# A change to a kernel

A Trainium2 kernel in raw Bass. Each change is traced through the code before it is run; then its result is given, and at the end why.

## The inputs

From the reference program:

~~~python
kernel_name = 'mk_decoder_preln_d1_seqx_r4_5b5f86'
~~~

The reference program's inputs, by name, type and shape:

~~~text
x: float32 [16, 256, 512]
ctx_2048: float32 [16, 256, 512]
itok_BxS_0_1023: int32 [16, 256]
L0_attn_W_lat: float32 [512, 128]
L0_attn_b_lat: float32 [128]
L0_attn_W_d: float32 [512, 2048]
L0_attn_b_d: float32 [2048]
L0_attn_W_proj: float32 [2048, 512]
L0_attn_b_proj: float32 [512]
L0_xattn_W_kvc: float32 [512, 128]
L0_xattn_W_dq: float32 [512, 192]
L0_xattn_W_uq: float32 [192, 2048]
L0_xattn_W_qr: float32 [192, 1024]
L0_xattn_W_uk: float32 [128, 2048]
L0_xattn_W_kr: float32 [128, 64]
L0_xattn_W_uv: float32 [128, 2048]
L0_xattn_W_o: float32 [2048, 512]
L0_ffn_gate_w: float32 [512, 7]
L0_ffn_expert_bias: float32 [7]
L0_ffn_shared_w1: float32 [1, 512, 512]
L0_ffn_shared_w2: float32 [1, 256, 512]
L0_ffn_routed_w1: float32 [7, 512, 512]
L0_ffn_routed_w2: float32 [7, 256, 512]
~~~

## The kernel

This version passes the check below. Parts that the changes do not touch are left out, as marked.

~~~python
import math
from contextlib import ExitStack
import concourse.bass as bass
from concourse import mybir
F32 = mybir.dt.float32
F32R = mybir.dt.float32r
BF16 = mybir.dt.bfloat16
I32 = mybir.dt.int32
U32 = mybir.dt.uint32
ALU = mybir.AluOpType
ACT = mybir.ActivationFunctionType
AX = mybir.AxisListType
P = 128
B, S, D = 16, 256, 512
# ... lines 15 to 19 left out
R = 64
# ... lines 21 to 23 left out
NT = B * ST
E, EP = 7, 8
F = 256
FC = F // P
TOP_K = 2
CAP = B * S // E
CT = -(-CAP // P)
SLOTS = CT * P
ROWS = E * SLOTS
DX = D + EP
# ... lines 34 to 36 left out
SEED = 2
# ... lines 38 to 44 left out
        if (per, k) not in self.known:
# ... lines 46 to 60 left out
    def done(self, per=1, k=0):
# ... lines 62 to 73 left out
class LayerNorm:
    PIECES = ST + 5 + ST
    def __init__(self, v, xt, stats, small, chain, at, step, out=None, tiles=ST):
        self.tiles = tiles
        self.v, self.xt, self.stats, self.chain, self.at, self.step = v, xt, stats, chain, at, step
# ... lines 79 to 81 left out
    def link(self, ins):
        self.links += 1
        ins.then_inc(self.chain, 1)
        self.v.wait_ge(self.chain, self.at(self.links))
    def moments(self, t):
        last = self.v.bn_stats(self.stats[:, t, 0:6], self.xt[:, t, :])
# ... lines 88 to 124 left out
def self_attention(nc, x, w_lat, b_lat, w_d, b_d, w_proj, b_proj, causal, ident_in, x1, raw, prefetch):
# ... lines 126 to 128 left out
    with ExitStack() as ctx:
        sems = []
        def sb(name, shape, dt=F32):
            return ctx.enter_context(nc.sbuf_tensor("a_" + name, shape, dt))
        def pb(name, shape):
            return ctx.enter_context(nc.psum_tensor("a_" + name, shape, F32))
        def sem(name):
            sems.append(ctx.enter_context(nc.semaphore("a_" + name)))
            return sems[-1]
# ... lines 138 to 148 left out
        ident = sb("ident", [P, P])
# ... lines 150 to 163 left out
        def flat(a):
# ... lines 165 to 167 left out
        x_ps = [pb(f"x_ps{n}", [P, 512]) for n in range(2)]
# ... lines 169 to 171 left out
        const_in = sem("const_in")
# ... lines 173 to 197 left out
        def split_lo(eng, n):
            _, hi, lo, width = pieces[n]
# ... lines 200 to 242 left out
        def _(act):
            def split(first, last):
                for n in range(first, last):
                    _, hi, _, width = pieces[n]
# ... lines 247 to 269 left out
            def exps(unit, h):
                act.wait_ge(s_masked, unit.done(h))
                n = h % 2
                act.activation(pr[n][:, 0:P], pr[n][:, 0:P], ACT.Exp, bias=top[n][:, 0:1], scale=-1.0,
                               accum_out=rsum[n][:, 0:1])
                act.activation(pr[n][:, P:PK], pr[n][:, P:PK], ACT.Exp, bias=top[n][:, 1:2], scale=-1.0,
                               accum_out=rsum[n][:, 1:2]).then_inc(p_exp, 1)
# ... lines 277 to 330 left out
        def _(v):
# ... lines 332 to 355 left out
            def masked(unit, h):
# ... lines 357 to 360 left out
                v.tensor_tensor_reduce(out=pr[n][:, P:PK], in0=s_ps[:, P:PK], in1=mask[:, P:PK], scale=-scale,
                                       scalar=3e38, op0=ALU.add, op1=ALU.min,
                                       accum_out=top[n][:, 1:2]).then_inc(s_masked, 1)
# ... lines 364 to 461 left out
        def _(pe):
# ... lines 463 to 465 left out
            def transposed_norm(batch):
                pe.wait_ge(xn_ready, batch.done(1, 1))
                for c in range(DC):
                    for t in range(ST):
                        at = (c % 2) * S + t * P
# ... lines 471 to 479 left out
            def latent_rows(batch):
                for n in range(2):
                    for t in range(ST):
                        at = n * S + t * P
# ... lines 484 to 582 left out
def cross_attention(nc, x1, ctx_t, seg_cols, w_kvc, w_dq, w_qr, kr_uv, w_o, trig, rot_cs, key_ids, ident_in, x2,
                    raw, r_uq, r_uk, r_uv, up_in, uv_in):
    scale = 1.0 / math.sqrt(L + R)
    with ExitStack() as outer:
        def osb(name, shape, dt=F32):
            return outer.enter_context(nc.sbuf_tensor("b_" + name, shape, dt))
# ... lines 589 to 599 left out
        ident, swap = osb("ident", [P, P]), osb("swap", [P, P], F32R)
# ... lines 601 to 607 left out
        with ExitStack() as ctx:
            sems = []
            def sb(name, shape, dt=F32):
                return ctx.enter_context(nc.sbuf_tensor("bw_" + name, shape, dt))
            def sem(name):
                sems.append(ctx.enter_context(nc.semaphore("bw_" + name)))
                return sems[-1]
# ... lines 615 to 703 left out
        with ExitStack() as ctx:
            sems = []
            def sb(name, shape, dt=F32):
                return ctx.enter_context(nc.sbuf_tensor("b_" + name, shape, dt))
            def pb(name, shape):
                return ctx.enter_context(nc.psum_tensor("b_" + name, shape, F32))
            def sem(name):
                sems.append(ctx.enter_context(nc.semaphore("b_" + name)))
                return sems[-1]
# ... lines 713 to 736 left out
            qa_ps, qr_ps, s_ps, t_ps, z_ps, x_ps = (pb(n, [P, 512]) for n in ("qa_ps", "qr_ps", "s_ps", "t_ps", "z_ps",
# ... lines 738 to 742 left out
            def flat(a):
# ... lines 744 to 1060 left out
            def _(g):
# ... lines 1062 to 1070 left out
                def make_mask(batch, n, col=None, moved=None):
# ... lines 1072 to 1080 left out
                    elif stage == 1:
                        g.wait_ge(distance, batch.done(ST, t + 1))
                        g.tensor_tensor(part, part, part, ALU.mult).then_inc(squared, 1)
# ... lines 1084 to 1088 left out
                def rotated(pair, j):
                    g.wait_ge(qr_out, pair.done(j))
                    g.tensor_tensor(qp[1][:], qplain[:], qp[0][:].bitcast(F32), ALU.subtract).then_inc(qp_lo, 1)
                    g.tensor_tensor(qcos[:], qplain[:], kcos[:], ALU.mult).then_inc(cos_done, 1)
                    g.wait_ge(cos_done, pair.done(j))
                    g.wait_ge(sin_done, pair.done(j))
                    g.tensor_tensor(qrot[:], qcos[:], qsin[:], ALU.add).then_inc(qr_rot, 1)
# ... lines 1096 to 1115 left out
            def _(pe):
                for s in (qa_mm, qr_mm, swap_mm, s_mm, t_mm, z_mm, o_mm):
                    pe.sem_inc(s, SEED)
                def norm_t(batch, n):
# ... lines 1120 to 1122 left out
                    for c in range(2):
                        for t in range(ST):
                            at = c * S + t * P
# ... lines 1126 to 1151 left out
                def latent_rows(batch):
                    pe.wait_ge(kr_sum, batch.done(1, 1))
                    for n in range(2):
                        for t in range(ST):
                            at = n * S + t * P
# ... lines 1157 to 1189 left out
                def probs_t(unit, h):
# ... lines 1191 to 1193 left out
                    for k in range(ST):
                        for t in range(ST):
                            at = k * S + t * P
# ... lines 1197 to 1238 left out
                with pe.Fori(0, B) as i:
                    val = Values(pe, i)
                    unit, pair, now, nxt = Unit(val), Pair(val), Batch(val, 0), Batch(val, 1)
                    for j in range(1, HP - 1):
# ... lines 1243 to 1249 left out
                        if j == 1:
                            pe.wait_ge(out_ready, now.done(1, SEED))
# ... lines 1252 to 1284 left out
                    projected(pair, H - 1, both)
                    probs_t(unit, H + 1)
                    scores(unit, pair, H + 2)
                    pe.wait_ge(kn_ready, nxt.done(1, 1))
# ... lines 1289 to 1295 stand in the diff
    PAIRS = NT // G // 2
    SPLIT_AT = 2
    with ExitStack() as ctx:
        sems = []
        def sb(name, shape, dt=F32):
            return ctx.enter_context(nc.sbuf_tensor("s_" + name, shape, dt))
        def pb(name, shape):
            return ctx.enter_context(nc.psum_tensor("s_ps_" + name, shape, F32))
        def sem(name):
            sems.append(ctx.enter_context(nc.semaphore("s_" + name)))
            return sems[-1]
        def parts(name, shape):
            return sb(name + "_hi", shape, F32R), sb(name + "_lo", shape, F32R)
        xn3, acc = sb("xn3", [P, NT, DX]), sb("acc", [P, NT, D])
        r1, r2 = xn3[:, NT - 8:NT - 4, 0:D], xn3[:, NT - 4:NT - 2, 0:D]
        w1p, w2p, wg = parts("w1", [P, DC, 2 * F]), parts("w2", [P, FC, D]), sb("wg", [P, DC, EP])
        zeros, eb = sb("zeros", [P, DX]), sb("eb", [P, EP])
        xs = sb("xs", [P, ST, D])
        stats, small = sb("stats", [P, G, 8]), [sb(f"small{n}", [P, 5, G]) for n in range(2)]
        tile_t = first.r1[:].rearrange("p c u n f -> p (c u n f)").rearrange("p (t c n) -> p t c n", t=G, c=DC)
        logit_t = [xs[0:EP, n, :] for n in range(2)]
        xt = parts("xt", [P, DC, S])
# ... lines 1318 to 1348 stand in the diff
        ln_chain, ln_ready, xn_ready = sem("ln_chain"), sem("ln_ready"), sem("xn_ready")
        wide_mm, wide_out = sem("wide_mm"), sem("wide_out")
        tile_mm, tile_out, logit_mm, logits_out, aff_ready = (sem("tile_mm"), sem("tile_out"), sem("logit_mm"),
                                                              sem("logits_out"), sem("aff_ready"))
        xs_ready, xt_mm, xt_hi, xt_lo = sem("xs_ready"), sem("xt_mm"), sem("xt_hi"), sem("xt_lo")
        gate_mm, up_mm = sem("gate_mm"), sem("up_mm")
# ... lines 1355 to 1362 stand in the diff
        x2_tiles = x2.rearrange("b (t p) c -> p (b t) c", p=P)
        ctx.callback(clear, nc, sems)
        block = ctx.enter_context(nc.Block())
        @block.sync
        def _(sp):
            sp.dma_start(acc[:, 0:G, :], x2_tiles[:, 0:G, :]).then_inc(x_in[0], 16)
            sp.dma_start(ident[:], ident_in).then_inc(gate_in, 16)
            sp.dma_start(wg[:], gate_w.rearrange("(c p) n -> p c n", p=P)).then_inc(gate_in, 16)
            sp.dma_start(acc[:, G:2 * G, :], x2_tiles[:, G:2 * G, :]).then_inc(x_in[1], 16)
            sp.dma_start(r1, w1.rearrange("(c p) n -> p c n", p=P)).then_inc(w_in, 16)
            sp.dma_start(r2, w2.rearrange("(c p) n -> p c n", p=P)).then_inc(w_in, 16)
            for dst, src in ((tri, low_tri), (base, slot_base.to_broadcast([P, EP])), (eb, bias.to_broadcast([P, EP]))):
                sp.dma_start(dst[:], src).then_inc(const_in, 16)
            sp.dma_start(ids[:, :, 0], token_ids).then_inc(ids_in, 16)
            with sp.Fori(0, PAIRS - 1) as i:
                val = Values(sp, i)
                arrived = val(16, 16)
                for n in range(2):
                    tiles = sp.snap((i * 2 + 2 + n) * G)
                    hold(sp, x_in[n], arrived, sp_step)
                    sp.dma_start(acc[:, bass.ds(tiles, G), :], x2_tiles[:, bass.ds(tiles, G), :]).then_inc(
                        x_in[n], 16)
            sp.wait_ge(zeroed, 1)
            for e in range(E):
                sp.dma_start(xg[e * SLOTS:(e + 1) * SLOTS, :].rearrange("(p t) d -> p t d", t=CT),
                             zeros[:].rearrange("p (o d) -> p o d", o=1).to_broadcast([P, CT, DX])).then_inc(
                                 cleared, 16)
            sp.wait_ge(wide_mm, NT // G)
# ... lines 1391 to 1393 left out
            def store(i):
                tile = sp.snap(i * ST)
                hold(sp, acc_ready, Values(sp, i)(1, 1 + SEED), sp_step)
                sp.dma_start(out_tiles[:, bass.ds(tile, ST), :], acc[:, bass.ds(tile, ST), :]).then_inc(stored, 16)
            with sp.Fori(0, B - 2) as i:
                store(i)
            sp.wait_ge(sent, 16 * 2 * NT)
            first.load(sp, slice(0, 1), 0)
            with sp.Fori(B - 2, B) as i:
                store(i)
            sp.wait_ge(cleared, 16 * E)
            sp.wait_ge(stored, 16 * B)
        @block.scalar
        def _(act):
            def gates(g):
                act.wait_ge(ln_ready, g + 1)
                rstd, shift = small[g % 2][:, 2, :], small[g % 2][:, 4, :]
                for t in range(G):
                    act.activation(xn3[:, g * G + t, 0:D], acc[:, g * G + t, :], ACT.Identity, bias=shift[:, t:t + 1],
                                   scale=rstd[:, t:t + 1]).then_inc(xn_ready, 1)
                if g:
                    wide_logits(g - 1)
                for t in range(G):
                    act.wait_ge(tile_mm, g * G + t + 1)
                    act.activation(tile_t[:, t, :, :].rearrange("p c t -> p (c t)"), tile_ps[t][:], ACT.Copy).then_inc(
                        tile_out, 1)
            def wide_logits(g):
                act.wait_ge(wide_mm, g + 1)
                act.activation(logit_t[g % 2], y_ps[g % 2][0:EP, :], ACT.Copy).then_inc(wide_out, 1)
            act.sem_inc(xn_ready, 2 * G)
            for g in range(2 * SPLIT_AT):
                gates(g)
# ... lines 1426 to 1433 stand in the diff
            act.wait_ge(logit_mm, NT // G)
            act.activation(xs[:], xn3[:, 0:ST, 0:D], ACT.Copy).then_inc(xs_ready, 1)
            act.wait_ge(logits_out, 1)
            act.activation(aff[:], logits[:], ACT.Sigmoid).then_inc(aff_ready, 1)
            def rows(i, shift, batch):
                act.wait_ge(xt_mm, batch.done(2, 0))
                tile = bass.ds(act.snap(((i + shift) % B) * ST), ST)
                act.activation(xs[:], xn3[:, tile, 0:D], ACT.Copy).then_inc(xs_ready, 1)
            def norm_t(batch, n):
                act.wait_ge(xt_mm, batch.done(2, n + 1))
                act.activation(xt[0][:, 2 * n:2 * n + 2, :].rearrange("p c t -> p (c t)"), x_ps[:],
                               ACT.Copy).then_inc(xt_hi, 1)
            def batch_of(i):
                val = Values(act, i)
                now, nxt = Batch(val, 0), Batch(val, 1)
                for n in range(FC):
# ... lines 1450 to 1456 left out
                    act.wait_ge(gated, now.done(FC, n + 1))
                    act.activation(gt[n][0][:], gate[n][:], ACT.Copy).then_inc(gt_hi, 1)
                norm_t(nxt, 1)
            norm_t(Batch(Values(act), 0), 0)
# ... lines 1461 to 1467 stand in the diff
            with act.Fori(SEARCHED, B) as i:
                batch_of(i)
        @block.vector
        def _(v):
            v.memset(zeros[:, 0:D + E], 0.0)
            v.memset(zeros[:, D + E:DX], NOWHERE).then_inc(zeroed, 1)
            for s in (ln_chain, acc_ready, search):
                v.sem_inc(s, SEED)
            def norm_of(i):
                val = Values(v, i)
                for n in range(2):
                    tiles = v.snap((i * 2 + n) * G)
                    hold(v, x_in[n], val(16, 16), v_step)
                    norm = LayerNorm(v, acc[:, bass.ds(tiles, G), :], stats, small[n], ln_chain,
                                     lambda k: val(2 * LN_LINKS, n * LN_LINKS + k + SEED), v_step, tiles=G)
                    for k in range(G):
                        norm.piece(k)
                    v.wait_ge(xn_ready, val(2 * G, (n + 1) * G))
                    for k in range(G, G + 5):
# ... lines 1487 to 1519 stand in the diff
                v.tensor_tensor(xt[1][:, half, :].rearrange("p c t -> p (c t)"), x_ps[:],
                                xt[0][:, half, :].rearrange("p c t -> p (c t)").bitcast(F32),
                                ALU.subtract).then_inc(xt_lo, 1)
# ... lines 1523 to 1544 stand in the diff
                v.tensor_tensor(gate[n][:], up_ps[n][:, 0:S], sil[n][:], ALU.mult).then_inc(gated, 1)
            def hidden_lo(now, n):
                v.wait_ge(gt_hi, now.done(FC, n + 1))
                v.tensor_tensor(gt[n][1][:], gate[n][:], gt[n][0][:].bitcast(F32), ALU.subtract).then_inc(gt_lo, 1)
# ... lines 1549 to 1572 stand in the diff
                tile = v.snap(i * ST)
                if searching:
                    try_bit(val, 0)
                hidden(now, 0)
                if searching:
# ... lines 1578 to 1589 left out
                for t in range(ST):
                    rows = acc[:, bass.ds(v.snap(tile + t), 1), :].rearrange("p o d -> p (o d)")
                    last = v.tensor_tensor(rows, y_ps[t][:], rows, ALU.add)
                last.then_inc(acc_ready, 1)
                if searching:
                    take_bit(val, 2)
# ... lines 1596 to 1641 stand in the diff
        @block.gpsimd
        def _(g):
            g.wait_ge(cleared, 16 * E)
            g.wait_ge(aff_kept, 1)
            g.wait_ge(routed, 1)
            for t in range(NT):
                for s in range(2):
                    g.indirect_dma_start(out=xg, out_offset=bass.IndirectOffsetOnAxis(slot_at[:, s, t:t + 1], 0),
                                         in_=xn3[:, t, :], in_offset=None, bounds_check=ROWS - 1,
                                         oob_is_err=False).then_inc(sent, 16)
            g.wait_ge(sent, 16 * 2 * NT)
        @block.tensor
        def _(pe):
            pe.wait_ge(gate_in, 32)
            def back(g):
                pe.wait_ge(wide_out, g + 1)
                for t in range(G):
                    at = (g * G + t) * EP
                    last = pe.transpose(count_ps[:, at:at + EP], logit_t[g % 2][:, t * P:(t + 1) * P],
                                        ident[0:EP, 0:EP])
                last.then_inc(logit_mm, 1)
            for g in range(NT // G):
                for t in range(G):
                    pe.wait_ge(xn_ready, (g + 2) * G + t + 1)
                    for c in range(DC):
                        last = pe.transpose(tile_ps[t][:, c * P:(c + 1) * P],
                                            xn3[:, g * G + t, c * P:(c + 1) * P], ident[:])
# ... lines 1669 to 1671 left out
                pe.wait_ge(tile_out, (g + 1) * G)
                for c in range(DC):
                    last = pe.matmul(y_ps[g % 2][0:EP, :], wg[:, c, :], tile_t[:, :, c, :], start=c == 0,
                                     stop=c == DC - 1)
                last.then_inc(wide_mm, 1)
            back(NT // G - 1)
            def norm_t(batch, n):
# ... lines 1679 to 1682 left out
                for c in range(2):
                    for t in range(ST):
                        where = c * S + t * P
                        last = pe.transpose(x_ps[:, where:where + P], xs[:, t, (2 * n + c) * P:(2 * n + c + 1) * P],
                                            ident[:])
# ... lines 1688 to 1695 stand in the diff
                pe.wait_ge(xt_lo, now.done(2, 2))
                for n in range(FC):
                    for bank, f, done in ((gate_ps[n], FC + n, gate_mm), (up_ps[n], n, up_mm)):
                        for c in range(DC):
                            last = product(pe, bank[:, 0:S], [w[:, c, f * P:(f + 1) * P] for w in w1p],
# ... lines 1701 to 1706 left out
                pe.wait_ge(acc_ready, now.done(1, SEED))
# ... lines 1708 to 1713 left out
                        norm_t(nxt, 1)
                last.then_inc(y_mm, 1)
                if searching:
                    count_tokens(val, 2)
# ... lines 1718 to 1736 stand in the diff
    def __init__(self, nc, ctx, w1, w2, xg):
        def sb(name, shape):
            return ctx.enter_context(nc.sbuf_tensor("e_" + name, shape, F32))
        self.r1, self.r2, self.xin = sb("r1", [P, DC, 2, FC, P]), sb("r2", [P, FC, D]), sb("xin", [P, CT, DX])
        self.w1_in, self.w2_in, self.x_in = (ctx.enter_context(nc.semaphore("e_" + n)) for n in ("w1_in", "w2_in",
                                                                                              "x_in"))
        self.w1, self.w2, self.xg = w1, w2, xg
# ... lines 1744 to 1751 left out
def routed_experts(nc, w1, w2, xg, out, first, ident):
# ... lines 1753 to 1755 left out
    with ExitStack() as ctx:
        sems = []
        def sb(name, shape, dt=F32):
            return ctx.enter_context(nc.sbuf_tensor("e_" + name, shape, dt))
        def pb(name, shape):
            return ctx.enter_context(nc.psum_tensor("e_ps_" + name, shape, F32))
        def sem(name):
            sems.append(ctx.enter_context(nc.semaphore("e_" + name)))
            return sems[-1]
# ... lines 1765 to 1767 left out
        w1p, w2p = [parts(f"w1_{n}", [P, DC, 2, P]) for n in range(FC)], parts("w2", [P, FC, D])
# ... lines 1769 to 1772 left out
        ysb = sb("ysb", [P, CT, D])
        meta_next, weight, token = sb("meta_next", [P, 2, CT]), sb("weight", [P, CT]), sb("token", [P, CT], U32)
        up_ps, gate_ps, x_ps, y_ps = ([pb(f"{name}{n}", [P, 512]) for n in range(2)] for name in ("up", "gt", "x", "y"))
# ... lines 1776 to 1787 left out
        def _(sp):
            with sp.Fori(0, E) as i:
                val = Values(sp, i)
                now = Batch(val, 0)
                nxt = sp.snap((i + 1) % E)
# ... lines 1793 to 1801 left out
        def _(act):
            act.sem_inc(y_out, SEED)
            def split1(batch, n, free):
# ... lines 1805 to 1807 left out
                act.activation(w1p[n][0][:], r1[:, :, :, n, :], ACT.Copy).then_inc(w1_hi, 1)
            def split2(batch, free):
# ... lines 1810 to 1812 left out
                act.activation(w2p[0][:], r2[:], ACT.Copy).then_inc(w2_hi, 1)
            def rows_t(batch, t):
                act.wait_ge(xt_mm, batch.done(CT, t + 1))
                act.activation(xt[0][:, :, t * P:(t + 1) * P], x_ps[t % 2][:].rearrange("p (c t) -> p c t", c=DC),
                               ACT.Copy).then_inc(xt_hi, 1)
# ... lines 1818 to 1820 left out
            def hidden(now, u):
                n, half = u // 2, u % 2
                act.wait_ge(gated, now.done(UNITS, u + 1 + SEED))
                act.activation(gt[0][:, n, half * HALF:(half + 1) * HALF], gate[u % 2][:], ACT.Copy).then_inc(gt_hi, 1)
            def output(now, t):
# ... lines 1826 to 1828 left out
                act.activation(ysb[:, t, :], y_ps[t % 2][:], ACT.Copy, scale=weight[:, t:t + 1]).then_inc(y_out, 1)
# ... lines 1830 to 1857 left out
        def _(v):
            v.sem_inc(gated, SEED)
            def rows_t(batch, t):
                v.wait_ge(xt_hi, batch.done(CT, t + 1))
                rows = slice(t * P, (t + 1) * P)
                v.tensor_tensor(xt[1][:, :, rows], x_ps[t % 2][:].rearrange("p (c t) -> p c t", c=DC),
                                xt[0][:, :, rows].bitcast(F32), ALU.subtract).then_inc(xt_lo, 1)
            def hidden(now, u):
                v.wait_ge(silu, now.done(UNITS, u + 1))
                v.wait_ge(up_mm, now.done(UNITS, u + 1))
                v.tensor_tensor(gate[u % 2][:], up_ps[u % 2][:, 0:HALF], sil[u % 2][:], ALU.mult).then_inc(gated, 1)
            def hidden_lo(now, u):
# ... lines 1870 to 1872 left out
                v.tensor_tensor(gt[1][:, n, cols], gate[u % 2][:], gt[0][:, n, cols].bitcast(F32),
                                ALU.subtract).then_inc(gt_lo, 1)
            def take_meta(col):
                v.tensor_copy(meta_next[:, 0, :], xin[:, :, col].rearrange("p t o -> p (t o)"))
                v.tensor_copy(meta_next[:, 1, :], xin[:, :, D + E:DX].rearrange("p t o -> p (t o)")).then_inc(
# ... lines 1878 to 1883 left out
            v.sem_inc(all_added, SEED)
# ... lines 1885 to 1904 left out
        def _(g):
            def split1(batch, n):
                g.wait_ge(w1_hi, batch.done(FC, n + 1))
                g.tensor_tensor(w1p[n][1][:], r1[:, :, :, n, :], w1p[n][0][:].bitcast(F32), ALU.subtract).then_inc(
                    w1_lo, 1)
            def split2(batch):
                g.wait_ge(w2_hi, batch.done(1, 1))
                g.tensor_tensor(w2p[1][:], r2[:], w2p[0][:].bitcast(F32), ALU.subtract).then_inc(w2_lo, 1)
            def add(now, t):
                done = now.done(CT, t + 1 + SEED)
                hold(g, y_out, done, g_step)
                g.indirect_dma_start(out=out, out_offset=bass.IndirectOffsetOnAxis(token[:, t:t + 1], 0),
                                     in_=ysb[:, t, :], in_offset=None, bounds_check=B * S - 1, oob_is_err=False,
                                     compute_op=ALU.add).then_inc(added, 16)
# ... lines 1919 to 1986 left out
def decoder_layer(nc, a, out):
# ... lines 1988 to 1992 left out
    for name in ("up_in", "uv_in"):
        sems.append(held.enter_context(nc.semaphore(name)))
# ... lines 1995 to 2013 left out
def kernel(**inputs):
# ... lines 2015 to 2024 left out
    def padded(a, shape):
        wide = np.zeros(shape, np.float32)
# ... lines 2027 to 2069 left out
~~~

## The check

Each version is built for the chip and then run in the instruction-level simulator with its race detector on. The run must end, and the outputs must be finite and agree with the reference within bounds. A version can fail by a data race, a semaphore race, a deadlock, NaN or inf, wrong values, a read of memory that it has not written, or a refusal by the build. The simulator fills memory that was never written with NaN and refuses most reads of bytes that still belong to an earlier tile.

## Change 1, to the kernel above

~~~diff
--- before.py
+++ after.py
@@ -1289,7 +1289,8 @@
                     mixed(pair, unit, HP)
 def shared_and_route(nc, x2, gate_w, bias, w1, w2, low_tri, slot_base, token_ids, ident_in, xg, out, first, ident):
     G = 4
-    BITS, DIGIT, LINKS = 30, 2, 6
+    BITS, DIGIT, LINKS = 30, 2, 5
+    LEAST_SCORE, LEAST_KEPT, BIG = 1.3e-38, 1.2e-38, 2.0 ** 14
     TRIED = 2 ** DIGIT - 1
     ROUNDS, PER = BITS // DIGIT, 3
     SEARCHED = ROUNDS // PER
@@ -1318,31 +1319,40 @@
         sil = [sb(f"sil{n}", [P, S]) for n in range(FC)]
         gate = [sb(f"gate{n}", [P, S]) for n in range(FC)]
         gt = [parts(f"gt{n}", [P, S]) for n in range(FC)]
-        W = [P, NT, EP]
+        W = [P, EP, NT]
         spare = first.xin[:].rearrange("p t d -> p (t d)")
-        rank, chosen, score, tied, kept, place, tot, cum, pick, tmp = (
-            spare[:, n * NT * EP:(n + 1) * NT * EP].rearrange("p (t e) -> p t e", e=EP) for n in range(10))
+        def in_spare(n, width=1):
+            return spare[:, n * NT * EP:(n + width) * NT * EP]
+        def by_expert(a):
+            return a.rearrange("p (e t) -> p e t", e=EP)
+        flags, cum, restart = in_spare(0, 2), in_spare(2, 2), in_spare(4, 2)
+        score, flipped = in_spare(6).rearrange("p (t e) -> p t e", e=EP), in_spare(7)
+        score_e = score.rearrange("p t e -> p e t")
+        net, chosen = by_expert(in_spare(8)), by_expert(in_spare(9))
+        over, tied = by_expert(flags[:, 0:NT * EP]), by_expert(flags[:, NT * EP:])
+        from_high, from_low = by_expert(cum[:, 0:NT * EP]), by_expert(cum[:, NT * EP:])
         logits, aff = sb("logits", W), sb("aff", W)
-        over3 = sb("over3", [P, TRIED, NT, EP])
-        beats, over = [over3[:, n, :, :] for n in range(2)], over3[:, 2, :, :]
-        scan = [sb(f"scan{n}", W) for n in range(2)]
-        by_expert = "p (e t) -> p e t"
-        score_t = scan[0][:].rearrange("p t e -> p (t e)").rearrange(by_expert, e=EP)
-        tried_t = over3[:].rearrange("p k t e -> p k (t e)").rearrange("p k (e t) -> p k e t", e=EP)
+        wins = sb("wins", [P, TRIED * EP, NT])
+        tried = wins[:].rearrange("p k t -> p (k t)").rearrange("p (k c) -> p k c", k=TRIED)
+        thr_wide = tried[0:EP, 0, 0:P]
         base, ids = sb("base", [P, EP]), sb("ids", [P, NT, 1])
-        cnt, need = sb("cnt", [P, EP]), sb("need", [P, EP])
-        cnt3, passed = sb("cnt3", [P, TRIED, EP]), sb("passed", [P, TRIED, EP])
-        bits, cand = (sb(n, [P, TRIED, EP], I32) for n in ("bits", "cand"))
-        thr, add = (sb(n, [P, EP], I32) for n in ("thr", "add"))
+        cnt, need, limit = sb("cnt", [P, EP]), sb("need", [P, EP]), sb("limit", [P, EP])
+        cnt3, passed = sb("cnt3", [P, TRIED]), sb("passed", [P, TRIED], I32)
+        bits, cand = (sb(n, [P, TRIED], I32) for n in ("bits", "cand"))
+        thr, add = (sb(n, [P, 1], I32) for n in ("thr", "add"))
+        same, same_of = sb("same", [P, P]), sb("same_of", [P, EP])
         ones, tri = sb("ones", [P, P]), sb("tri", [P, P])
-        dest, has, at = (sb(n, [P, 2, NT]) for n in ("dest", "has", "at"))
+        slot = sb("slot", [P, 2, NT])
         slot_at = sb("slot_at", [P, 2, NT], U32)
         up_ps = [pb(f"up{n}", [P, 512]) for n in range(FC)]
         gate_ps = [pb(f"gt{n}", [P, 512]) for n in range(FC)]
         x_ps, count_ps = pb("x", [P, 512]), pb("count", [P, 512])
         y_ps = [pb(f"y{n}", [P, D]) for n in range(ST)]
         tile_ps = [*gate_ps, *up_ps]
-        pre_ps, tot_ps = x_ps[:, 0:NT * EP], x_ps[:, NT * EP:2 * NT * EP]
+        before_over, before_tied = by_expert(x_ps[:, 0:NT * EP]), by_expert(x_ps[:, NT * EP:2 * NT * EP])
+        flip_ps, digit_ps = count_ps[:, 0:NT * EP], count_ps[:, NT * EP:NT * EP + TRIED]
+        thr_ps = count_ps[:, NT * EP + EP:NT * EP + 2 * EP]
+        over_ps = count_ps[:, NT * EP + 2 * EP:NT * EP + 3 * EP]
         w_in, w_hi, w_lo, gate_in, const_in, zeroed, cleared = (sem("w_in"), sem("w_hi"), sem("w_lo"), sem("gate_in"),
                                                                 sem("const_in"), sem("zeroed"), sem("cleared"))
         x_in = [sem(f"x_in{n}") for n in range(2)]
@@ -1355,8 +1365,11 @@
         silu, gated, gt_hi, gt_lo = sem("silu"), sem("gated"), sem("gt_hi"), sem("gt_lo")
         y_mm, acc_ready = sem("y_mm"), sem("acc_ready")
         chain, search = sem("chain"), sem("search")
-        counted, total_mm, sums_in, sums_mm = sem("counted"), sem("total_mm"), sem("sums_in"), sem("sums_mm")
+        counted, total_mm, sums_mm = sem("counted"), sem("total_mm"), sem("sums_mm")
         sums_read, routed, sent = sem("sums_read"), sem("routed"), sem("sent")
+        scored, flip_mm, thr_in, thr_mm, flags_in, cum_in, over_in = (
+            sem("scored"), sem("flip_mm"), sem("thr_in"), sem("thr_mm"), sem("flags_in"), sem("cum_in"),
+            sem("over_in"))
         ids_in, aff_kept, stored = sem("ids_in"), sem("aff_kept"), sem("stored")
         sp_step, v_step = sem("sp_step"), sem("v_step")
         weights = [(r1, w1p), (r2, w2p)]
@@ -1426,8 +1439,10 @@
             act.wait_ge(w_in, 32)
             for raw, w in weights:
                 act.activation(w[0][:], raw, ACT.Copy).then_inc(w_hi, 1)
+            for g in range(2 * SPLIT_AT, NT // G - 2):
+                gates(g)
             act.wait_ge(w_lo, len(weights))
-            for g in range(2 * SPLIT_AT, NT // G):
+            for g in range(NT // G - 2, NT // G):
                 gates(g)
             wide_logits(NT // G - 1)
             act.wait_ge(xn_ready, NT + 2 * G)
@@ -1461,7 +1476,7 @@
             norm_t(Batch(Values(act), 0), 1)
             act.wait_ge(aff_ready, 1)
             act.wait_ge(ids_in, 16)
-            act.activation(xn3[:, :, D:D + E], aff[:, :, 0:E], ACT.Copy)
+            act.activation(xn3[:, :, D:D + E], aff[:, 0:E, :].rearrange("p e t -> p t e"), ACT.Copy)
             act.activation(xn3[:, :, D + E:DX], ids[:], ACT.Copy).then_inc(aff_kept, 1)
             with act.Fori(0, SEARCHED) as i:
                 batch_of(i)
@@ -1487,33 +1502,43 @@
                         norm.piece(k)
                     v.scalar_tensor_tensor(small[n][:, 4, :], stats[:, :, 6], -1.0, norm.y, ALU.mult,
                                            ALU.mult).then_inc(ln_ready, 1)
-            with v.Fori(0, SPLIT_AT) as i:
+            with v.Fori(0, PAIRS - 1) as i:
                 norm_of(i)
             for n, (raw, w) in enumerate(weights):
                 v.wait_ge(w_hi, n + 1)
                 v.tensor_tensor(w[1][:], raw, w[0][:].bitcast(F32), ALU.subtract).then_inc(w_lo, 1)
-            with v.Fori(SPLIT_AT, PAIRS) as i:
+            with v.Fori(PAIRS - 1, PAIRS) as i:
                 norm_of(i)
             count = [0]
             def link(ins):
                 count[0] += 1
                 ins.then_inc(chain, 1)
                 v.wait_ge(chain, count[0])
-            def used(a):
-                return a[:, :, 0:E]
-            def wide(a, n=NT):
-                return a[:, 0:E].rearrange("p (o e) -> p o e", o=1).to_broadcast([P, n, E])
-            for a in (rank, score, kept, tied, over3, cnt, cnt3):
-                v.memset(a[:], 0.0)
+            def wide(a):
+                return a.rearrange("p (e o) -> p e o", o=1).to_broadcast([P, E, NT])
+            for a in (spare[:, 0:10 * NT * EP], cnt[:]):
+                v.memset(a, 0.0)
             v.memset(ones[:], 1.0)
             v.memset(thr[:].bitcast(F32), 0.0)
+            for e in range(E):
+                v.memset(limit[:, e:e + 1], e - (E - 1) + TOP_K - 0.5)
             for k in range(TRIED):
-                last = v.memset(bits[:, k, :], (k + 1) << (BITS - DIGIT))
+                last = v.memset(bits[:, k:k + 1], (k + 1) << (BITS - DIGIT))
             link(last)
+            v.memset(restart, 1.0)
+            v.wait_ge(gate_in, 32)
+            link(v.tensor_reduce(same_of[:], ident[:].rearrange("p (t e) -> p e t", e=EP), AX.X, ALU.add))
+            v.tensor_copy(same[:].rearrange("p (t e) -> p t e", e=EP),
+                          same_of[:].rearrange("p (o e) -> p o e", o=1).to_broadcast([P, P // EP, EP]))
+            for k in range(2):
+                v.memset(by_expert(restart[:, k * NT * EP:(k + 1) * NT * EP])[:, :, 0:1], 0.0)
             v.wait_ge(const_in, 48)
+            v.tensor_scalar(tri[:], tri[:], 1.0, None, ALU.subtract)
+            link(v.tensor_scalar(base[:], base[:], 1.0, None, ALU.add))
             v.wait_ge(logit_mm, NT // G)
-            v.tensor_tensor(logits[:], count_ps[:, 0:NT * EP].rearrange("p (t e) -> p t e", e=EP),
-                            eb[:].rearrange("p (o e) -> p o e", o=1).to_broadcast(W), ALU.add).then_inc(logits_out, 1)
+            v.tensor_tensor(logits[:].rearrange("p e t -> p t e"), flip_ps.rearrange("p (t e) -> p t e", e=EP),
+                            eb[:].rearrange("p (o e) -> p o e", o=1).to_broadcast([P, NT, EP]), ALU.add).then_inc(
+                                logits_out, 1)
             def norm_t(batch, n):
                 v.wait_ge(xt_hi, batch.done(2, n + 1))
                 half = slice(2 * n, 2 * n + 2)
@@ -1523,22 +1548,22 @@
             norm_t(Batch(Values(v), 0), 0)
             norm_t(Batch(Values(v), 0), 1)
             v.wait_ge(aff_ready, 1)
-            for e in range(E):
-                one = aff[:, :, e:e + 1]
-                b = beats[e % 2]
-                if e:
-                    v.tensor_tensor(b[:, :, 0:e], one.to_broadcast([P, NT, e]), aff[:, :, 0:e], ALU.is_gt)
-                    last = v.memset(b[:, :, e:e + 1], 0.0)
-                if e < E - 1:
-                    last = v.tensor_tensor(b[:, :, e + 1:E], one.to_broadcast([P, NT, E - 1 - e]), aff[:, :, e + 1:E],
-                                           ALU.is_ge)
-                link(last)
-                link(v.tensor_tensor(used(rank), used(rank), used(b), ALU.add))
-            link(v.tensor_scalar(used(chosen), used(rank), TOP_K - 0.5, None, ALU.is_lt))
-            link(v.tensor_tensor(used(score), used(aff), used(chosen), ALU.mult))
-            v.memset(over3[:], 0.0)
-            v.tensor_copy(score_t, score[:].rearrange("p t e -> p e t"))
-            link(v.tensor_copy(cand[:], bits[:]))
+            first_of = [0]
+            for d in range(1, E):
+                first_of.append(first_of[-1] + E - d)
+            beats = [wins[:, first_of[d - 1]:first_of[d], :] for d in range(1, E)]
+            for d in range(1, E):
+                last = v.tensor_tensor(beats[d - 1], aff[:, 0:E - d, :], aff[:, d:E, :], ALU.is_ge)
+            link(last)
+            for d in range(1, E):
+                link(v.tensor_tensor(net[:, d:E, :], net[:, d:E, :], beats[d - 1], ALU.add))
+                link(v.tensor_tensor(net[:, 0:E - d, :], net[:, 0:E - d, :], beats[d - 1], ALU.subtract))
+            link(v.tensor_tensor(chosen[:, 0:E, :], net[:, 0:E, :], wide(limit[:, 0:E]), ALU.is_lt))
+            v.scalar_tensor_tensor(score_e[:, 0:E, :], aff[:, 0:E, :], LEAST_SCORE, chosen[:, 0:E, :], ALU.max,
+                                   ALU.mult).then_inc(scored, 1)
+            v.tensor_copy(cand[:], bits[:])
+            v.wait_ge(flip_mm, 1)
+            link(v.tensor_copy(flipped, flip_ps))
             def hidden(now, n):
                 v.wait_ge(silu, now.done(FC, n + 1))
                 v.wait_ge(up_mm, now.done(FC, n + 1))
@@ -1549,24 +1574,20 @@
             def try_bit(val, k):
                 v.wait_ge(search, val(PER * LINKS, k * LINKS + SEED))
                 for n in range(TRIED):
-                    least = cand[:, n, 0:E].bitcast(F32).rearrange("p (e o) -> p e o", o=1).to_broadcast([P, E, NT])
-                    last = v.tensor_tensor(tried_t[:, n, 0:E, :], score_t[:, 0:E, :], least, ALU.is_ge)
-                last.then_inc(search, 1)
-                v.wait_ge(search, val(PER * LINKS, k * LINKS + 1 + SEED))
-                v.tensor_reduce(cnt3[:], tried_t, AX.X, ALU.add).then_inc(counted, 1)
+                    last = v.tensor_scalar(tried[:, n, :], flipped, cand[:, n:n + 1].bitcast(F32), None, ALU.is_ge,
+                                           ALU.add, accum_out=cnt3[:, n:n + 1])
+                last.then_inc(counted, 1)
             def take_bit(val, k):
                 at_link = lambda n: val(PER * LINKS, k * LINKS + n + SEED)
                 v.wait_ge(total_mm, val(PER, k + 1))
-                v.scalar_tensor_tensor(passed[:].rearrange("p k e -> p (k e)"), count_ps[:, 0:TRIED * EP], CAP - 0.5,
-                                       bits[:].rearrange("p k e -> p (k e)"), ALU.is_gt, ALU.mult).then_inc(search, 1)
-                v.wait_ge(search, at_link(2))
-                v.tensor_reduce(add[:], passed[:].rearrange("p k e -> p e k"), AX.X, ALU.max).then_inc(search, 1)
+                v.scalar_tensor_tensor(passed[:], digit_ps, CAP - 0.5, bits[:], ALU.is_gt, ALU.mult).then_inc(search, 1)
+                v.wait_ge(search, at_link(1))
+                v.tensor_reduce(add[:], passed[:], AX.X, ALU.max).then_inc(search, 1)
                 v.tensor_scalar(bits[:], bits[:], DIGIT, None, ALU.logical_shift_right).then_inc(search, 1)
+                v.wait_ge(search, at_link(3))
+                v.tensor_tensor(thr[:], thr[:], add[:], ALU.bitwise_or).then_inc(search, 1)
                 v.wait_ge(search, at_link(4))
-                v.tensor_tensor(thr[:], thr[:], add[:], ALU.bitwise_or).then_inc(search, 1)
-                v.wait_ge(search, at_link(5))
-                v.tensor_tensor(cand[:], bits[:], thr[:].rearrange("p (o e) -> p o e", o=1).to_broadcast([P, TRIED, EP]),
-                                ALU.bitwise_or).then_inc(search, 1)
+                v.tensor_tensor(cand[:], bits[:], thr[:].to_broadcast([P, TRIED]), ALU.bitwise_or).then_inc(search, 1)
             def batch_of(i, searching):
                 val = Values(v, i)
                 now, nxt = Batch(val, 0), Batch(val, 1)
@@ -1596,46 +1617,30 @@
             with v.Fori(0, SEARCHED) as i:
                 batch_of(i, True)
             v.wait_ge(search, ROUNDS * LINKS + SEED)
-            least = thr[:].bitcast(F32)
-            v.tensor_tensor(used(over), used(score), wide(least), ALU.is_gt)
-            link(v.tensor_tensor(used(tied), used(score), wide(least), ALU.is_equal))
-            v.tensor_reduce(cnt[:, 0:E], used(over).rearrange("p t e -> p e t"), AX.X, ALU.add)
-            link(v.tensor_tensor(used(tied), used(tied), used(chosen), ALU.mult))
-            v.sem_inc(sums_in, 1)
-            def places(k, of):
-                v.wait_ge(sums_mm, k)
-                v.tensor_copy(place[:], pre_ps.rearrange("p (t e) -> p t e", e=EP))
-                v.tensor_copy(scan[0][:], tot_ps.rearrange("p (t e) -> p t e", e=EP))
-                v.tensor_copy(tot[:], tot_ps.rearrange("p (t e) -> p t e", e=EP)).then_inc(sums_read, 1)
-                v.wait_ge(sums_read, k)
-                d, n = 1, 0
-                while d < NT:
-                    v.tensor_copy(scan[1 - n][:, 0:d, :], scan[n][:, 0:d, :])
-                    link(v.tensor_tensor(scan[1 - n][:, d:, :], scan[n][:, d:, :], scan[n][:, 0:NT - d, :], ALU.add))
-                    d, n = 2 * d, 1 - n
-                link(v.tensor_tensor(place[:], place[:], scan[n][:], ALU.add))
-                link(v.tensor_tensor(place[:], place[:], tot[:], ALU.subtract))
-            places(1, tied)
-            link(v.tensor_scalar(need[:, 0:E], count_ps[:, 0:E], -1.0, float(CAP), ALU.mult, ALU.add))
-            link(v.tensor_tensor(used(tmp), used(place), wide(need[:]), ALU.is_lt))
-            link(v.tensor_tensor(used(tmp), used(tmp), used(tied), ALU.mult))
-            link(v.tensor_tensor(used(kept), used(over), used(tmp), ALU.add))
-            v.sem_inc(sums_in, 1)
-            places(2, kept)
-            link(v.tensor_tensor(used(place), used(place), wide(base[:]), ALU.add))
-            v.tensor_copy(cum[:, :, 0:1], kept[:, :, 0:1])
-            link(v.memset(cum[:, :, E:EP], 0.0))
-            for e in range(1, E):
-                link(v.tensor_tensor(cum[:, :, e:e + 1], cum[:, :, e - 1:e], kept[:, :, e:e + 1], ALU.add))
-            for s in range(2):
-                link(v.tensor_scalar(used(pick), used(cum), float(s + 1), None, ALU.is_equal))
-                link(v.tensor_tensor(used(pick), used(pick), used(kept), ALU.mult))
-                link(v.tensor_reduce(has[:, s, :], used(pick), AX.X, ALU.add))
-                link(v.tensor_tensor(used(tmp), used(pick), used(place), ALU.mult))
-                link(v.tensor_reduce(dest[:, s, :], used(tmp), AX.X, ALU.add))
-            link(v.tensor_scalar(at[:], has[:], -4.0 * ROWS, 4.0 * ROWS, ALU.mult, ALU.add))
-            link(v.tensor_tensor(at[:], at[:], dest[:], ALU.add))
-            link(v.tensor_copy(slot_at[:], at[:]))
+            v.tensor_scalar(thr_wide, thr[0:EP, :].bitcast(F32).to_broadcast([EP, P]), LEAST_KEPT, None,
+                            ALU.max).then_inc(thr_in, 1)
+            v.wait_ge(thr_mm, 1)
+            least = wide(thr_ps[:, 0:E])
+            v.tensor_tensor(over[:, 0:E, :], score_e[:, 0:E, :], least, ALU.is_gt)
+            v.tensor_tensor(tied[:, 0:E, :], score_e[:, 0:E, :], least, ALU.is_equal).then_inc(flags_in, 1)
+            v.wait_ge(flags_in, 1)
+            v.tensor_reduce(cnt[:, 0:E], over[:, 0:E, :], AX.X, ALU.add).then_inc(over_in, 1)
+            v.tensor_tensor_scan(cum, restart, flags, 0.0, ALU.mult, ALU.add).then_inc(cum_in, 1)
+            v.wait_ge(sums_mm, 1)
+            link(v.tensor_scalar(need[:, 0:E], over_ps[:, 0:E], -1.0, float(CAP), ALU.mult, ALU.add))
+            v.tensor_tensor(net[:, 0:E, :], before_tied[:, 0:E, :], wide(need[:, 0:E]), ALU.min)
+            link(v.tensor_tensor(chosen[:, 0:E, :], before_tied[:, 0:E, :], wide(need[:, 0:E]), ALU.is_lt))
+            v.tensor_tensor(net[:, 0:E, :], before_over[:, 0:E, :], net[:, 0:E, :], ALU.add).then_inc(sums_read, 1)
+            link(v.tensor_tensor(chosen[:, 0:E, :], chosen[:, 0:E, :], tied[:, 0:E, :], ALU.mult))
+            v.tensor_tensor(net[:, 0:E, :], net[:, 0:E, :], wide(base[:, 0:E]), ALU.add)
+            link(v.tensor_tensor(chosen[:, 0:E, :], chosen[:, 0:E, :], over[:, 0:E, :], ALU.add))
+            v.scalar_tensor_tensor(from_high[:, 0:E, :], chosen[:, 0:E, :], -BIG, net[:, 0:E, :], ALU.mult, ALU.add)
+            link(v.scalar_tensor_tensor(from_low[:, 0:E, :], chosen[:, 0:E, :], BIG, net[:, 0:E, :], ALU.mult, ALU.add))
+            v.tensor_reduce(slot[:, 0, :], from_high[:, 0:E, :].rearrange("p e t -> p t e"), AX.X, ALU.min)
+            link(v.tensor_reduce(slot[:, 1, :], from_low[:, 0:E, :].rearrange("p e t -> p t e"), AX.X, ALU.max))
+            v.tensor_scalar(slot_at[:, 0, :], slot[:, 0, :], BIG - 1.0, None, ALU.add)
+            link(v.tensor_scalar(slot[:, 1, :], slot[:, 1, :], BIG + 1.0, None, ALU.subtract))
+            link(v.scalar_tensor_tensor(slot_at[:, 1, :], slot[:, 1, :], -2.0, slot[:, 1, :], ALU.mult, ALU.max))
             v.sem_inc(routed, 1)
             with v.Fori(SEARCHED, B) as i:
                 batch_of(i, False)
@@ -1688,8 +1693,7 @@
                 last.then_inc(xt_mm, 1)
             def count_tokens(val, k):
                 pe.wait_ge(counted, val(PER, k + 1))
-                pe.matmul(count_ps[:, 0:TRIED * EP], ones[:], cnt3[:].rearrange("p k e -> p (k e)"), start=True,
-                          stop=True).then_inc(total_mm, 1)
+                pe.matmul(digit_ps, same[:], cnt3[:], start=True, stop=True).then_inc(total_mm, 1)
             def batch_of(i, searching):
                 val = Values(pe, i)
                 now, nxt = Batch(val, 0), Batch(val, 1)
@@ -1718,19 +1722,22 @@
             first = Batch(Values(pe), 0)
             norm_t(first, 0)
             norm_t(first, 1)
+            pe.wait_ge(scored, 1)
+            for k in range(2):
+                last = pe.transpose(flip_ps[:, k * P:(k + 1) * P],
+                                    score[:, k * P // EP:(k + 1) * P // EP, :].rearrange("p t e -> p (t e)"), ident[:])
+            last.then_inc(flip_mm, 1)
             with pe.Fori(0, SEARCHED) as i:
                 batch_of(i, True)
-            flat = "p t e -> p (t e)"
-            pe.wait_ge(const_in, 48)
-            pe.wait_ge(sums_in, 1)
-            pe.matmul(count_ps[:, 0:EP], ones[:], cnt[:], start=True, stop=True)
-            for k, flags in enumerate((tied, kept)):
-                pe.wait_ge(sums_in, k + 1)
-                if k:
-                    pe.wait_ge(sums_read, k)
-                pe.matmul(pre_ps, tri[:], flags[:].rearrange(flat), start=True, stop=True)
-                pe.matmul(tot_ps, ones[:], flags[:].rearrange(flat), start=True, stop=True).then_inc(sums_mm, 1)
-            pe.wait_ge(sums_read, 2)
+            pe.wait_ge(thr_in, 1)
+            pe.transpose(thr_ps, thr_wide, ident[0:EP, 0:EP]).then_inc(thr_mm, 1)
+            pe.wait_ge(flags_in, 1)
+            pe.matmul(x_ps[:], tri[:], flags, start=True, stop=False)
+            pe.wait_ge(over_in, 1)
+            pe.matmul(over_ps, ones[:], cnt[:], start=True, stop=True)
+            pe.wait_ge(cum_in, 1)
+            pe.matmul(x_ps[:], ones[:], cum, start=False, stop=True).then_inc(sums_mm, 1)
+            pe.wait_ge(sums_read, 1)
             with pe.Fori(SEARCHED, B) as i:
                 batch_of(i, False)
 class Expert:
~~~

### Trace

1. The diff in order.
 - Constants: LINKS 6 to 5; LEAST_SCORE, LEAST_KEPT and BIG are new.
 - Buffers: W becomes [P, EP, NT]. Ten views in `spare` are renamed, `wins`, `same`, `same_of`, `limit` and `slot` are added, and the search tiles shrink to [P, 3] and [P, 1]. New PSUM views sit in x_ps and count_ps.
 - Semaphores: sums_in goes; scored, flip_mm, thr_in, thr_mm, flags_in, cum_in and over_in come.
 - ACT: gates 4 and 5 move ahead of the w_lo wait, and the affinity copy is permuted.
 - DVE: norm_of is split at PAIRS-1. Setup, ranking, digit search and placement are rewritten.
 - PE: count_tokens uses `same`; the transposes and the closing matmuls are new.

2. Sizes. ST = 256/128 = 2, so NT = 32 and NT*EP = 256. CT is ceil(585/128) = 5, DX = 520, and `spare` has 2600 columns against 10*256 = 2560 used. `wins` has 24 rows, and the pairwise results need 6+5+4+3+2+1 = 21. Both fit.

3. Gates. G = 4, NT//G = 8, PAIRS = 4. DVE now runs pairs 0..2 (groups 0..5), then makes the low weights, then runs groups 6 and 7. ACT runs groups 0..3, splits the high weights, runs groups 4 and 5, waits for w_lo = 2, then runs 6 and 7. Could group 4 or 5 overwrite raw weights? r1 is xn3 tiles 24..27 and r2 tiles 28..29; groups 4 and 5 write tiles 16..23. Does the ordering close a cycle? DVE's pair 2 needs xn_ready from groups 4 and 5, which ACT now issues before waiting on w_lo. The order is consistent.

4. DVE setup, `tensor_reduce`. The new line is `link(v.tensor_reduce(same_of[:], ident[:].rearrange("p (t e) -> p t e", e=EP), AX.X, ALU.add))`. ident is a [P, P] identity: it serves as the transpose operand for 128-partition inputs, and `ident[0:EP, 0:EP]` slices it. The rearranged input is therefore [128, 16, 8], with e innermost.
 Which axis does AX.X reduce? `v.tensor_reduce(cnt[:, 0:E], over[:, 0:E, :], AX.X, ALU.add)` takes [128, 7, 32] to [128, 7]. `tensor_reduce(slot[:, 0, :], from_high[...].rearrange("p e t -> p t e"), AX.X, ...)` takes [128, 32, 7] to [128, 32]. The removed `tensor_reduce(cnt3[:], tried_t, AX.X, ...)` took [P, 3, 8, 32] to [P, 3, 8]. AX.X is the innermost dimension.
 The result of the new line is thus [128, 16], one value per t, while `same_of` is `sb("same_of", [P, EP])`, that is [128, 8]. Sixteen results per partition are offered to eight elements.

5. Can the mismatch be intended? The next line reads `same_of[:].rearrange("p (o e) -> p o e", o=1).to_broadcast([P, P // EP, EP])`, so same_of is indexed by e, with width 8. A one-hot of p mod 8 requires summing over t, which means the view "p e t". The written view sums over e and gives a one-hot of p // 8, with 16 entries. The meaning and the shape both disagree. The Trainium skill's page on DVE scalar operands and write accounting says the elements written must match the destination pattern exactly, in both directions, or the NEFF hangs. The operands are therefore illegal whatever the data. A shape check while building is the natural place to meet this; no printed line shows that check.

6. Ranking. For d = 1, beats holds aff[e-d] >= aff[e]. net[e] gains lower experts that win and loses the higher ones that e beats, so net = rank - (E-1-e). limit[e] = e - 6 + 1.5 gives rank < 1.5, the former test. Each update is linked, and net was zeroed by the linked memset of `spare`. This holds.

7. Transposes. `scored` follows the score write; column e = 7 comes from the memset. Each half turns 128 (t, e) columns into partitions, so partition p holds expert p mod 8. The two halves fill count_ps columns 0..255, and the logits were read there before `scored`. DVE copies flip_ps after flip_mm. This placement confirms that `same` must group by p mod 8.

8. Search semaphore. The increments in take_bit are passed 1, add 2, bits 3, thr 4 and cand 5, so LINKS = 5. The waits at 1, 3 and 4 come after the right writers, and try_bit waits for k*5 + SEED. In round 0, value SEED passes at once; the last total is 15*5 + SEED, as the wait after the loop asks. `counted` is incremented on the last of three in-order instructions. The count closes.

9. Placement. flags_in is raised on `tied`, and the scan and the count reduce wait for it. PE opens x_ps with tri-1 over 512 columns, then over_ps in another bank, then adds ones times cum with start=False; the x_ps group is not cleared between. Inclusive cum over t with tri-1 gives earlier tiles plus the tri count. over_ps and thr_ps share a bank, but over_in follows the DVE reads of thr_ps. x_ps and over_ps are read after sums_mm, and PE waits for sums_read before reuse.

10. Slots. net holds one more than the row, since base gained 1. A kept expert gives net - BIG + BIG - 1 for the first slot; an unkept one yields about 16383 or more, beyond ROWS-1 = 4479. With none kept, slot 1 is near -12000, and -2 times that is out of range, hence skipped. With exactly one kept, both scatters name the same row with the same data; the printed lines do not settle how that is judged, and it would only be met later in the run.

11. Weighing. The reduce in step 4 is wrong on every schedule and is met while the vector program is being assembled, before anything runs. If it were somehow let through, wrong counts or a hang would follow, but an output of 8 against a result of 16 should be refused first. The doubtful duplicate scatter ranks below it. The forecast is a refusal by the build.

Verdict before the run: the build refuses it (chance of passing: 4 in 100).

### Result

The version failed with a data race.

~~~text
RaceCondition: Single-core race (core 0)
WRITE(xg) without proper synchronization with prior op WRITE(xg) that updates s_sent to 16, but this WRITE only waited on s_sent >= 0. Both are SDMA packets (numbered per (queue, engine) ring, over the whole run, in the order their producers registered them): prior is packet #0 on SWDGE queue 0 (qPoolDynamic) engine 0; current is packet #1 on SWDGE queue 0 (qPoolDynamic) engine 0: same ring (engine 0), but no packet from #0 up to (not including) #1 carries DMB or WB, and a bit on the later packet itself orders nothing before it. Remedy: DMB or WB on the earlier packet (or one between them) if  [cut]
Prior Instruction I-5133 :  PL DMACopy out=[dt.float32@xg_set:[[520, 4480], [1, 520]]] in=[dt.float32@s_xn3_set:[[16640, 128], [1, 520]], dt.uint32@s_slot_at_set:[[64, 128], [1, 1]], R[Pool_val_4479_5131]] queue=qPoolDynamic mode=Copy oob_is_err=False cce_op=AluOpType.bypass single_packet=False ant_dge_precooked=False  update:S[s_sent]+=16
Current Instruction I-5136 :  PL DMACopy out=[dt.float32@xg_set:[[520, 4480], [1, 520]]] in=[dt.float32@s_xn3_set:[[16640, 128], [1, 520]], dt.uint32@s_slot_at_set+32:[[64, 128], [1, 1]], R[Pool_val_4479_5134]] queue=qPoolDynamic mode=Copy oob_is_err=False cce_op=AluOpType.bypass single_packet=False ant_dge_precooked=False  update:S[s_sent]+=16
~~~

## Trying a fix

Step 10 found it: with exactly one expert kept, I-5133 (s = 0) and I-5136 (`s_slot_at_set+32`, s = 1) write the same `xg` row, and the second waited only for `s_sent` >= 0. The second index must leave the range; the message's remedy is cut.

~~~diff
--- before.py
+++ after.py
@@ -1641,5 +1641,6 @@
             v.tensor_scalar(slot_at[:, 0, :], slot[:, 0, :], BIG - 1.0, None, ALU.add)
             link(v.tensor_scalar(slot[:, 1, :], slot[:, 1, :], BIG + 1.0, None, ALU.subtract))
-            link(v.scalar_tensor_tensor(slot_at[:, 1, :], slot[:, 1, :], -2.0, slot[:, 1, :], ALU.mult, ALU.max))
+            link(v.scalar_tensor_tensor(slot[:, 0, :], slot[:, 0, :], BIG - 1.0, slot[:, 1, :], ALU.add, ALU.is_ge))
+            link(v.scalar_tensor_tensor(slot_at[:, 1, :], slot[:, 0, :], BIG, slot[:, 1, :], ALU.mult, ALU.max))
             v.sem_inc(routed, 1)
             with v.Fori(SEARCHED, B) as i:
~~~

The new flag is 1 when the second row does not exceed the first. One or no kept expert then gives index 16384, beyond 4479, and the scatter skips it; two kept experts retain distinct rows. The added link counts itself on `chain`. Wrong values, from the grouping that step 4 doubted, or another race hidden behind the scatter remain the risk, since later code has not yet run. Chance of passing: 76 in 100.

The patched version passed the check.

The run confirms that with the duplicate row sent out of range the check ends clean; the patched version was not run on a chip. It cures the fault: one-kept tokens are scattered once, with no wait added between the two scatters and nothing of the change given up, at the price of one more linked instruction and its wait on `chain`. The forecast's risk "from the grouping that step 4 doubted" did not exist: `same_of` is unpatched and the check passed.

## Why change 1 failed

The message states the deciding rule: an earlier packet's write does not order a later write on the same ring; the Trainium skill's DMA page agrees. Before the change, an absent second choice had `has` = 0, and `-4.0 * ROWS, 4.0 * ROWS` sent it out of bounds. On a chip both writes carry identical bytes from `xn3[:, t, :]`, so either order leaves the right row: only the checker objects (not run).

The trace in hindsight. Step 10 stood on the fault but left it open: "the printed lines do not settle how that is judged". The two `indirect_dma_start` calls have no wait between them, so under a race detector a shared row is a race, whatever the bytes. Its arithmetic for that row, and the bound 4479, are right.

Step 4 was false. It read the reduce's view as "p t e", but the line is `ident[:].rearrange("p (t e) -> p e t", e=EP)`. That gives [128, 8, 16], reduced to [128, 8], which fits `same_of`. Rereading the line shows this. Step 5's mismatch and step 11's ranking fall with it, and so does the forecast of a refusal. The line stands untouched in the patched version, which passed.

Step 3 has a false sentence too. `xn_ready` is seeded with `2 * G`, so `v.wait_ge(xn_ready, val(2 * G, (n + 1) * G))` makes DVE's pair 2 wait for groups 2 and 3; on DVE, groups 4 and 5 are awaited only by pair 3. Its conclusion that the order is consistent still holds.

To carry over. When a rewrite derives two scatter indices from a min and a max, work out the case of a single candidate: both may name one row, and two unordered DMAs to it are reported even with equal bytes.
